# A change to a kernel

A Trainium2 kernel in raw Bass. Each change is traced through the code before it is run; then its result is given, and at the end why.

## The inputs

The reference program's inputs, by name, type and shape:

~~~text
x: float32 [50000, 128]
src: int32 [25000]
dst: int32 [25000]
L0_gnn_W1: float32 [128, 256]
L0_gnn_b1: float32 [256]
L0_gnn_W2: float32 [256, 128]
L0_gnn_b2: float32 [128]
L1_gnn_W_msg: float32 [128, 128]
L1_gnn_b_msg: float32 [128]
L1_gnn_W_att: float32 [256, 1]
L1_gnn_b_att: float32 [1]
L1_gnn_W_ih: float32 [384, 128]
L1_gnn_b_ih: float32 [384]
L1_gnn_W_hh: float32 [384, 128]
L1_gnn_b_hh: float32 [384]
L1_gnn_gamma: float32 [128]
L1_gnn_beta: float32 [128]
~~~

## The kernel

This version passes the check below. Parts that the changes do not touch are left out, as marked.

~~~python
from contextlib import ExitStack
import concourse.bass as bass
import numpy as np
from concourse import mybir
N = 50000
E = 25000
D = 128
P = 128
J = 4
GN = J * P
NG = -(-N // GN)
NP = NG * GN
NT = NG * J
TAIL = N - (NG - 1) * GN
U = 4
KEPT = 54
FREE = NG - KEPT
# ... lines 18 to 31 left out
AD_CHUNKS = [min(P, NT - at) for at in range(0, NT, P)]
# ... lines 33 to 47 left out
        self.cols = cols
# ... lines 49 to 56 left out
class Group:
    def __init__(self, i, c, kept=None, unroll=U):
        self.i, self.c, self.unroll = i, c, unroll
        self.index = i * unroll + c
        self.fixed = isinstance(i, int)
        self.kept = self.index >= FREE if self.fixed else kept
    def slot(self, k):
        return self.c % k
    def done(self):
        return self.i * self.unroll + (self.c + 1)
    def freed(self, k):
        return self.i * self.unroll + (self.c + 1 - k)
    def pairs(self):
        return self.i * (self.unroll // 2) + (self.c + 1) // 2
    def dma(self, k, n=1):
        return self.i * (16 * n * (self.unroll // k)) + 16 * n * (self.c // k + 1)
    def dma_freed(self, k, n=1):
        return self.i * (16 * n * (self.unroll // k)) + 16 * n * (self.c // k)
def groups_of_slot(u, k):
    return len(range(u, NG, k))
def wait_all_dmas(eng, slots, n=1, groups=NG):
    for u, sem in enumerate(slots):
        eng.wait_ge(sem, 16 * n * len(range(u, groups, len(slots))))
def wait(eng, sem, value):
    if isinstance(value, int) and value <= 0:
        return
    eng.wait_ge(sem, value)
def in_register(eng, value):
    return value if isinstance(value, int) else eng.to_reg(value)
def run_pass(eng, step, lag, kept_only=False, unroll=U):
    def at(i, u, kept=None):
        def group_of(stage_lag):
            g = Group(i, u - stage_lag, kept, unroll)
            return None if g.fixed and not (FREE if kept_only else 0) <= g.index < NG else g
        return group_of
    first, border, last = -(-(lag + unroll) // unroll), FREE // unroll, NG // unroll
    if not kept_only:
        for t in range(first * unroll):
            step(at(t // unroll, t % unroll))
        with eng.Fori(first, border) as i:
            for u in range(unroll):
                step(at(i, u, False))
    for t in range(border * unroll, (border + first) * unroll):
        step(at(t // unroll, t % unroll))
    with eng.Fori(border + first, last) as i:
        for u in range(unroll):
# ... lines 103 to 109 stand in the diff
            return ctx.enter_context(nc.sbuf_tensor(name, shape, dt))
        def sem(name):
            return ctx.enter_context(nc.semaphore(name))
        def sems(name, k):
            return [sem(f"{name}{u}") for u in range(k)]
        XP = nc.dram_tensor("XP", [NG, P, J * D], F32).ap()
        G2 = nc.dram_tensor("G2", [NG, P, J * D], F32).ap()
        MT = nc.dram_tensor("MT", [NG, P, J * DM], F32).ap()
        SUM = nc.dram_tensor("SUM", [NG, P, J * D], F32).ap()
        SUMM = nc.dram_tensor("SUMM", [NG, P, J * DM], F32).ap()
        OWN = nc.dram_tensor("OWN", [NG, P, J * D], F32).ap()
        YT = nc.dram_tensor("YT", [NG, P, GN], F32).ap()
# ... lines 122 to 135 stand in the diff
        ones = sb("ones", [P, P])
        after = sb("after", [P, P])
        iota_b = sb("iota_b", [P, BACK + WIDE])
        part_n = sb("part_n", [P, 1])
# ... lines 140 to 155 left out
        DINV = sb("DINV", [P, NT])
        DSQ = sb("DSQ", [P, NT])
# ... lines 158 to 200 left out
        def kept(g, at=0, n=GN):
            return keep[:, bass.ds((g.index - FREE) * GN + at, n)]
        spare = [tile[:].rearrange("p j d -> p (j d)") for tile in gath]
# ... lines 204 to 249 left out
        win_eq = after_steps[:, 0:(W + 1) * P].rearrange("p (w e) -> p w e", w=W + 1)
        first_steps.close()
        pages = several("page", 28, [P, J * DM])[::-1]
        def names(*counts):
# ... lines 254 to 260 stand in the diff
        c_y, c_ad, c_h, c_hn, c_a, c_r, c_z, c_t, (c_sq,) = names(4, 4, 4, 4, 2, 2, 2, 2, 1)
        c_sg = pages[25:27]
        o_h, o_y, o_t, o_o = names(4, 4, 4, 4)
        loaded = sem("loaded")
        w_loaded = sem("w_loaded")
        consts = sem("consts")
        oh_ready = sem("oh_ready")
        oh_used = sem("oh_used")
        steps_ready = sem("steps_ready")
        deg_plus = sem("deg_plus")
        rooted = sem("rooted")
        coarse = sem("coarse")
        c_rows = sem("c_rows")
        starts_sb = sem("starts_sb")
        windows = sem("windows")
        windows_f = sem("windows_f")
        windows_T = sem("windows_T")
        held_steps = sem("held_steps")
        run_steps = sem("run_steps")
        fold_steps = sem("fold_steps")
        dinv_ready = sem("dinv_ready")
        ready = sem("ready")
        dchain = sem("dchain")
        block = ctx.enter_context(nc.Block())
        gen = {k: sem("q_" + k) for k in "tables clear idx colT rows rows2 msg same prod att attd new out place total".split()}
        x_in, s_st = sems("x_in", 4), sems("s_st", 4)
# ... lines 287 to 294 stand in the diff
        h_st, ad_st = sems("h_st", 4), sem("ad_st")
        c_iny, c_ina, h_in = sems("c_iny", 4), sems("c_ina", 4), sems("h_in", 4)
        c_sgs, c_oh, c_agg, c_aT, c_pr, c_pz, c_pi, c_rs, c_zs, c_t1, c_t2, c_ns, c_ds, c_zd, c_hh, c_sqs = (
            sem("c_" + k) for k in "sg oh agg aT pr pz pi rs zs t1 t2 ns d zd hh sqs".split())
        bn_v, bn_r, bn_ok = sem("bn_v"), sem("bn_r"), sem("bn_ok")
        o_iny, o_st = sems("o_iny", 4), sems("o_st", 4)
        o_q, o_tr, o_s6, o_sd, o_dq, o_var, o_root, o_rs, o_oo = (sem("o_" + k) for k in "q tr s6 sd dq var root rs oo".split())
        W_LOADS = 15
        CONSTS = 15
        ROUND = 16 * FREE // 4
        def general_clear(sp, n, table, width, stored):
            flag = sp.value_load(slow_i[0:1, 0:1], min_val=0, max_val=1)
            with sp.If(flag > 0):
                stored()
                with sp.Fori(0, NG) as g:
                    sp.dma_start(table[bass.ds(g, 1)].rearrange("a p n -> (a p) n"), zeros[:, 0:J * width])\
                      .then_inc(gen["clear"], 16)
            stored()
        def general_pool(pool, n, rows, sums, width):
            q = gen
            flag = pool.value_load(slow_i[0:1, 0:1], min_val=0, max_val=1)
            with pool.If(flag > 0):
                pool.wait_ge(q["clear"], 16 * NG * (n + 1))
                last_row = pool.to_reg(NP - 1)
                with pool.Fori(0, ET) as t:
# ... lines 320 to 322 left out
                    pool.indirect_dma_start(e_msg[:, 0:width], None, rows, bass.IndirectOffsetOnAxis(ap=one_src[:, 0:1], axis=0),
                                            bounds_check=last_row, oob_is_err=False).then_inc(q["rows"], 16)
                    pool.indirect_dma_start(e_sum[:, 0:width], None, sums, bass.IndirectOffsetOnAxis(ap=one_tab[:, 0:1], axis=0),
                                            bounds_check=last_row, oob_is_err=False).then_inc(q["rows2"], 16)
                    if n == 2:
                        pool.indirect_dma_start(e_tgt[:, 0:width], None, rows, bass.IndirectOffsetOnAxis(ap=one_tab[:, 0:1], axis=0),
# ... lines 329 to 331 left out
                    pool.indirect_dma_start(sums, bass.IndirectOffsetOnAxis(ap=one_out[:, 0:1], axis=0), e_new[:, 0:width], None,
# ... lines 333 to 341 left out
        def general_tensor(pe, n, width):
            flag = pe.value_load(slow_i[0:1, 0:1], min_val=0, max_val=1)
            q = gen
            with pe.If(flag > 0):
                with pe.Fori(0, ET) as t:
                    pe.wait_ge(q["idx"], t + (n * ET + 1))
                    nc.tensor.transpose(bank[5][:, 0:P], e_col[:], ident[:]).then_inc(q["colT"], 1)
                    pe.wait_ge(q["same"], t + (n * ET + 1))
                    nc.tensor.matmul(bank[6][:, 0:width], e_same[:], e_msg[:, 0:width], start=True, stop=True).then_inc(q["prod"], 1)
        def general_vector(dve, n, width, link):
            flag = dve.value_load(slow_i[0:1, 0:1], min_val=0, max_val=1)
            q = gen
            with dve.If(flag > 0):
                with dve.Fori(0, ET) as t:
# ... lines 356 to 358 left out
                    nc.vector.tensor_scalar(e_col[:], ones[:], e_dstf[:, bass.ds(t, 1)], None, ALU.mult).then_inc(q["idx"], 1)
# ... lines 360 to 368 left out
                    dve.wait_ge(q["rows"], t * 16 + (16 * n * ET + 16))
# ... lines 370 to 388 left out
        def _(sp):
            sp.dma_start(dst_e[:], dst[0:EP].rearrange("(p k) -> p k", p=P)).then_inc(loaded, 16)
            sp.dma_start(src_e[:], src[0:EP].rearrange("(p k) -> p k", p=P)).then_inc(loaded, 16)
            for t, a in ((w1_sb, w1), (wih_sb, wih), (whh_sb, whh), (b1_sb, b1), (bih_sb, bih), (bhh_sb, bhh)):
                sp.dma_start(t[:], a).then_inc(w_loaded, 16)
            sp.dma_start(w2_sb[:], w2.rearrange("(k p) o -> p k o", k=2)).then_inc(w_loaded, 16)
            sp.dma_start(wm_sb[:], wmsg).then_inc(w_loaded, 16)
            sp.dma_start(watt_sb[:, 0:1], watt[0:D]).then_inc(w_loaded, 16)
            sp.dma_start(watt_sb[:, 1:2], watt[D:2 * D]).then_inc(w_loaded, 16)
            sp.dma_start(gb_sb[:, 0:1], gamma).then_inc(w_loaded, 16)
            sp.dma_start(gb_sb[:, 1:2], beta).then_inc(w_loaded, 16)
            sp.dma_start(batt_sb[:, 0:1], batt.partition_broadcast(P)).then_inc(w_loaded, 16)
            sp.dma_start(b2_row[:], b2.partition_broadcast(P)).then_inc(w_loaded, 16)
            sp.dma_start(bm_row[:], bmsg.partition_broadcast(P)).then_inc(w_loaded, 16)
            with sp.Fori(0, KEPT) as i:
                sp.dma_start(keep[:, bass.ds(i * GN, GN)], x[bass.ds(i + FREE, 1)].rearrange("a p n -> (a p) n")).then_inc(kept_in, 16)
            def scale(group_of):
                if (g := group_of(0)) and not g.kept:
                    k = g.slot(4)
                    wait(sp, s_done, g.freed(4))
                    sp.dma_start(s_x[k], group_of_table(x, g)).then_inc(x_in[k], 16)
                if g := group_of(3):
# ... lines 411 to 413 left out
                    if g.kept:
                        wait(sp, s_half, half)
                    sp.dma_start(group_of_table(XP, g), s_o[k]).then_inc(s_st[k], 16)
# ... lines 417 to 427 stand in the diff
                    wait(sp, a_gs, g.done())
                    sp.dma_start(group_of_table(G2, g), a_g[k]).then_inc(a_st[k], 16)
                    wait(sp, a_rs, g.done())
                    sp.dma_start(group_of_table(OWN, g), a_r[k]).then_inc(a_st[k], 16)
            run_pass(sp, conv, 6)
            general_clear(sp, 1, SUM, D, lambda: wait_all_dmas(sp, a_st, 2))
            def norm(group_of):
                if g := group_of(0):
                    k = g.slot(4)
                    wait(sp, n_zz, g.freed(4))
                    if g.fixed and g.index < 4:
                        wait(sp, n_agg, g.index)
                    sp.dma_start(n_r[k], group_of_table(OWN, g)).then_inc(n_in[k], 16)
                if g := group_of(6):
                    k = g.slot(4)
                    wait(sp, n_trc, g.done())
                    sp.dma_start(group_of_table(YT, g), n_T[k]).then_inc(n_yst[k], 16)
                if g := group_of(8):
                    k = g.slot(8)
                    wait(sp, n_mc, g.done())
                    sp.dma_start(group_of_table(MT, g), n_m[k][:]).then_inc(n_mst[k], 16)
                    if not g.kept:
                        wait(sp, n_hk, g.done())
                        sp.dma_start(group_of_table(HN, g), n_h[g.slot(4)]).then_inc(h_st[g.slot(4)], 16)
            run_pass(sp, norm, 8, unroll=8)
            sp.wait_ge(n_ad, 1)
            for q, rows in enumerate(AD_CHUNKS):
                sp.dma_start(ad_rows[q * P:q * P + rows, :], n_r[0][0:rows, q * P:(q + 1) * P]).then_inc(ad_st, 16)
            def stored():
                wait_all_dmas(sp, n_yst)
                wait_all_dmas(sp, n_mst)
                sp.wait_ge(ad_st, 16 * len(AD_CHUNKS))
                wait_all_dmas(sp, h_st, 1, FREE)
            general_clear(sp, 2, SUMM, DM, stored)
            def gru(group_of):
# ... lines 463 to 469 stand in the diff
                    wait(sp, c_ds, g.freed(4))
                    wait(sp, c_pz, g.freed(4))
                    sp.dma_start(c_y[k], group_of_table(YT, g)).then_inc(c_iny[k], 16)
                    if not g.kept:
                        wait(sp, c_t1, g.freed(4))
                        sp.dma_start(c_hn[k], group_of_table(HN, g)).then_inc(h_in[k], 16)
                if (g := group_of(7)) and not g.kept:
                    k = g.slot(4)
                    wait(sp, c_hh, g.done())
                    sp.dma_start(group_of_table(HT, g), c_h[k]).then_inc(h_st[k], 16)
            run_pass(sp, gru, 7)
            wait_all_dmas(sp, h_st, 2, FREE)
            sp.wait_ge(c_sqs, NG)
            def final(group_of):
                if g := group_of(0):
                    k = g.slot(4)
                    wait(sp, o_tr, g.freed(4))
                    if not g.kept:
                        wait(sp, o_q, g.freed(4))
                        sp.dma_start(o_h[k], group_of_table(HT, g)).then_inc(h_in[k], 16)
                    sp.dma_start(o_y[k], group_of_table(YT, g)).then_inc(o_iny[k], 16)
                if g := group_of(9):
                    k = g.slot(4)
                    wait(sp, o_oo, g.done())
                    sp.dma_start(group_of_table(out, g), o_o[k]).then_inc(o_st[k], 16)
            run_pass(sp, final, 9, unroll=8)
            wait_all_dmas(sp, o_st)
        @block.gpsimd
        def _(pool):
# ... lines 499 to 501 left out
            nc.gpsimd.iota(bound_c[:, 0:1], [[0, 1]], base=FAST_COLS[0][0], channel_multiplier=GN, **exact).then_inc(consts, 1)
            nc.gpsimd.iota(bound_c[:, 1:2], [[0, 1]], base=FAST_COLS[1][0], channel_multiplier=GN, **exact).then_inc(consts, 1)
            nc.gpsimd.iota(bound_c[:, 2:3], [[0, 1]], base=FAST_COLS[2][0], channel_multiplier=GN, **exact).then_inc(consts, 1)
            nc.gpsimd.iota(bound_r[:, 0, :], [[GN, NG]], base=FAST_COLS[0][0], channel_multiplier=0, **exact).then_inc(consts, 1)
            nc.gpsimd.iota(bound_r[:, 1, :], [[GN, NG]], base=FAST_COLS[1][0], channel_multiplier=0, **exact).then_inc(consts, 1)
            nc.gpsimd.iota(bound_r[:, 2, :], [[GN, NG]], base=FAST_COLS[2][0], channel_multiplier=0, **exact).then_inc(consts, 1)
# ... lines 508 to 520 left out
            for w in range(W):
                nc.gpsimd.indirect_dma_start(c_row[0:NG, w, :], None, dst[0:EP].rearrange("(a b) -> a b", b=ET),
                                             bass.IndirectOffsetOnAxis(ap=coarse_i[0:NG, w:w + 1], axis=0)).then_inc(c_rows, 16)
            pool.wait_ge(starts_sb, 1)
            for arr, win in ((src, win_src), (dst, win_dst)):
                flat = arr.rearrange("(a b) -> a b", b=1)
                for w in range(W):
                    nc.gpsimd.indirect_dma_start(win[0:NG, w, :], None, flat,
                                                 bass.IndirectOffsetOnAxis(ap=start_i[0:NG, w:w + 1], axis=0)).then_inc(windows, 16)
            def gathers(n, rows, sums, sums_by_row, width, used_rows, stored):
                flag = pool.value_load(slow_i[0:1, 0:1], min_val=0, max_val=1)
                with pool.If(flag < 1):
                    last_row = pool.to_reg(NP - 1)
                    stored()
                    for index in range(NG):
                        g = Group(index // U, index % U)
                        k = g.slot(4)
                        wait(pool, used_rows, g.freed(4))
                        for w in range(W):
                            at = w * NG + index
                            nc.gpsimd.indirect_dma_start(gath[k][:, w, 0:width], None, rows,
                                                         bass.IndirectOffsetOnAxis(ap=ROWI[:, at:at + 1], axis=0),
# ... lines 543 to 547 left out
                general_pool(pool, n, rows, sums_by_row, width)
                with pool.If(flag > 0):
                    for index in range(NG):
                        g = Group(index // U, index % U)
                        k = g.slot(4)
                        wait(pool, used_rows, g.freed(4))
                        nc.gpsimd.dma_start(gath[k][:, :, 0:width],
                                            sums[index].rearrange("p (j d) -> p j d", d=width)).then_inc(landed[k], 16)
# ... lines 556 to 559 left out
            def conv_rows_stored():
                wait_all_dmas(pool, a_st, 2)
                pool.wait_ge(a_agg, NG)
            def norm_rows_stored():
                wait_all_dmas(pool, n_yst)
# ... lines 565 to 570 stand in the diff
            pool.wait_ge(bn_ok, 2)
            for index in range(NG):
                g = Group(index // 8, index % 8, unroll=8)
                k = g.slot(4)
                if not g.kept:
                    wait(pool, h_in[k], g.dma(4) + ROUND)
                wait(pool, o_tr, g.freed(4))
                nc.gpsimd.tensor_scalar(o_t[k], kept(g) if g.kept else o_h[k], bn[:, 5:6], bn[:, 6:7],
                                        ALU.mult, ALU.add).then_inc(o_q, 1)
        @block.scalar
        def _(act):
# ... lines 582 to 593 left out
            act.wait_ge(dinv_ready, 1)
            act.wait_ge(kept_in, 16 * KEPT)
            def scale(group_of):
                if g := group_of(0):
                    k = g.slot(4)
                    if g.fixed and g.index == U - 1:
# ... lines 600 to 602 left out
                    if g.kept:
                        wait(act, s_half, g.freed(4) - FREE)
                    nc.scalar.activation(scl[k][:], DINV[:, bass.ds(g.index * J, J)], ACT.Copy).then_inc(s_dd, 1)
                    if not g.kept:
                        wait(act, x_in[k], g.dma(4))
                    wait(act, s_st[k], g.dma_freed(4))
                    wait(act, s_dd, g.done())
                    for j in range(3 if g.kept else 0, J):
                        own = slice(j * D, (j + 1) * D)
                        last = nc.scalar.activation(s_o[k][:, own], kept(g, j * D, D) if g.kept else s_x[k][:, own],
                                                    ACT.Copy, scale=scl[k][:, j:j + 1])
                    last.then_inc(s_done, 1)
# ... lines 615 to 625 stand in the diff
                    wait(act, a_hid, g.done())
# ... lines 627 to 643 stand in the diff
                    k = g.slot(4)
                    wait(act, n_var, g.done())
                    nc.scalar.activation(st_q[k][:], st_v[k][:], ACT.Sqrt, bias=eps_sb[:, 0:1], scale=1.0 / D).then_inc(n_root, 1)
                if g := group_of(3):
# ... lines 648 to 650 left out
                    for j in range(J):
                        last = nc.scalar.activation(n_m[g.slot(8)][:, j * DM:j * DM + D], n_z[k][:, j * D:(j + 1) * D], ACT.Identity,
                                                    bias=st_m[k][:, j:j + 1], scale=st_r[k][:, j:j + 1])
                    last.then_inc(n_yy, 1)
                if g := group_of(5):
# ... lines 656 to 659 left out
                    nc.scalar.activation(n_T[k], bank[2 + g.slot(2)][:], ACT.Copy).then_inc(n_trc, 1)
                if g := group_of(7):
                    k = g.slot(4)
                    wait(act, n_hn, g.done())
                    if not g.kept:
                        wait(act, h_st[k], g.dma_freed(4))
                    nc.scalar.activation(kept(g) if g.kept else n_h[k], bank[6 + g.slot(2)][:], ACT.Copy).then_inc(n_hk, 1)
            run_pass(act, norm, 7, unroll=8)
            act.wait_ge(n_zz, NG)
            act.wait_ge(n_adt, 1)
            nc.scalar.activation(n_r[0], bank[3][:], ACT.Copy).then_inc(n_ad, 1)
# ... lines 671 to 675 left out
            def gru(group_of, mode):
# ... lines 677 to 685 left out
                if g := group_of(2):
# ... lines 687 to 689 left out
                    nc.scalar.activation(c_a[k], bank[k][:], ACT.Copy).then_inc(c_aT, 1)
# ... lines 691 to 695 left out
                if g := group_of(0):
                    k = g.slot(4)
                    wait(act, c_ina[k], g.dma(4))
                    wait(act, landed[k], mode.gathered(2, g))
# ... lines 700 to 704 left out
                if g := group_of(5):
# ... lines 706 to 709 left out
                    nc.scalar.activation(c_sq[:, 0:n], kept(g, 0, n) if g.kept else c_h[k], ACT.Square,
                                         accum_out=hsq[:, bass.ds(g.index, 1)]).then_inc(c_sqs, 1)
# ... lines 712 to 721 left out
            def final(group_of):
                if (g := group_of(3)) and g.c % 2:
                    k = g.slot(8) // 2
                    wait(act, o_var, g.pairs())
                    nc.scalar.activation(p_q[k][:], p_v[k][:], ACT.Sqrt, bias=eps_sb[:, 0:1], scale=1.0 / D).then_inc(o_root, 1)
# ... lines 727 to 737 left out
        def _(dve):
# ... lines 739 to 753 left out
            def one_hots(n):
# ... lines 755 to 757 left out
                def one_hot_pairs(made, parts, width, pairs):
                    return nc.vector.tensor_tensor(made[:, slot, 0:pairs], col_h[:, 0:width, :].unsqueeze(1).to_broadcast([P, pairs, width, 2]),
                                                   parts[:, at:at + pairs, :].unsqueeze(2).to_broadcast([P, pairs, width, 2]), ALU.is_equal)
# ... lines 761 to 775 left out
            for w in range(W):
                link(nc.vector.scalar_tensor_tensor(c_less[q], c_rowf[q, w, :], bound_c[q, w:w + 1], ones[q, 0:1].to_broadcast([NG, ET]),
# ... lines 778 to 786 left out
            dve.wait_ge(deg_plus, 1)
            link(nc.vector.reciprocal(DINV[:], root[:]))
            link(nc.vector.tensor_tensor(t_a[:], DINV[:], DINV[:], ALU.mult))
            link(nc.vector.tensor_tensor(t_b[:], t_a[:], deg[:], ALU.mult))
# ... lines 791 to 797 stand in the diff
                link(nc.vector.tensor_scalar(tmp, of, 7, J - 1, ALU.logical_shift_right, ALU.bitwise_and))
                link(nc.vector.tensor_tensor(to, to, tmp, ALU.bitwise_or))
                link(nc.vector.tensor_scalar(tmp, of, 9, 9, ALU.logical_shift_right, ALU.logical_shift_left))
                link(nc.vector.tensor_tensor(to, to, tmp, ALU.bitwise_or))
            def per_window(col):
                return col[q].unsqueeze(2).to_broadcast([NG, W, P])
# ... lines 804 to 844 left out
            table_row(e_src[:], src_e[:], hi_i[:])
            table_row(e_dst[:], dst_e[:], hi_i[:])
            nc.vector.tensor_copy(e_rowf[:], e_dst[:])
            link(nc.vector.tensor_copy(e_dstf[:], dst_e[:]))
# ... lines 849 to 854 stand in the diff
                    wait(dve, s_dd, g.done())
                    wait(dve, s_st[k], g.dma_freed(4))
                    for j in range(3):
                        last = nc.vector.tensor_scalar(s_o[k][:, j * D:(j + 1) * D], kept(g, j * D, D),
# ... lines 859 to 861 left out
            link(nc.vector.reciprocal(win_wd[q], win_q[q]))
            link(nc.vector.tensor_tensor(win_run[q], win_wd[q], win_wd[q], ALU.mult))
            link(nc.vector.tensor_tensor(win_run[q], win_run[q], win_deg[q], ALU.mult))
            link(nc.vector.tensor_scalar(win_run[q], win_run[q], -0.5, 1.5, ALU.mult, ALU.add))
            nc.vector.tensor_tensor(win_wd[q], win_wd[q], win_run[q], ALU.mult).then_inc(run_steps, 1)
            dve.wait_ge(run_steps, 4)
            link(nc.vector.tensor_copy(WD[:, 0:WT], bank[7][:, 0:WT]))
            dve.wait_ge(kept_in, 16 * KEPT)
            run_pass(dve, scale, 0, kept_only=True)
            flag = dve.value_load(slow_i[0:1, 0:1], min_val=0, max_val=1)
            with dve.If(flag > 0):
                nc.vector.tensor_copy(LOC[:], part_n[:, 0:1].to_broadcast([P, J * NG])).then_inc(gen["tables"], 1)
                nc.vector.tensor_copy(WD[:].rearrange("p (j g) -> p j g", j=J), DINV[:].rearrange("p (g j) -> p j g", j=J))\
# ... lines 875 to 878 left out
            row_b2 = b2_row[:].unsqueeze(1).to_broadcast([P, J, D])
            def by_tile(rows):
                return rows.rearrange("p (j d) -> p j d", j=J)
            def both_ways(step, lag, unroll=U):
                flag = dve.value_load(slow_i[0:1, 0:1], min_val=0, max_val=1)
                with dve.If(flag < 1):
                    run_pass(dve, lambda group_of: step(group_of, FAST), lag, unroll=unroll)
                with dve.If(flag > 0):
                    run_pass(dve, lambda group_of: step(group_of, SLOW), lag, unroll=unroll)
# ... lines 888 to 922 stand in the diff
                if g := group_of(2):
                    k = g.slot(4)
                    wait(dve, n_in[k], g.dma(4))
# ... lines 926 to 928 left out
                if g := group_of(0):
                    wait(dve, n_agg, g.freed(2))
                    for w, shift in enumerate(mode.shifts):
                        last = nc.vector.tensor_scalar(onehot[g.slot(2)][:, w * mode.wide:(w + 1) * mode.wide],
                                                       iota_b[:, BACK - shift:BACK - shift + mode.wide],
                                                       column(LOC, g, w), column(WD, g, w), ALU.is_equal, ALU.mult)
                    last.then_inc(n_oh, 1)
                if g := group_of(8):
# ... lines 937 to 939 left out
                    nc.vector.tensor_copy(AD_ALL[:, bass.ds(g.index * J, J)], both[:, :, 1:2].rearrange("p j a -> p (j a)"))
                    nc.vector.tensor_tensor(by_tile(n_m[g.slot(8)][:])[:, :, D:DM], both,
                                            batt_sb[:].unsqueeze(1).to_broadcast([P, J, 2]), ALU.add).then_inc(n_mc, 1)
# ... lines 943 to 953 left out
            def normaliser(g, e, s6, sd, rooted_, dq, var, rs):
# ... lines 955 to 959 left out
                if g:
                    k = g.slot(4)
                    wait(dve, s6, g.done())
                    part = [st6[k][:, :, n:n + 1].rearrange("p j a -> p (j a)") for n in range(6)]
                    nc.vector.tensor_tensor(st_d[k][:], part[1], part[4], ALU.subtract).then_inc(sd, 1)
                    nc.vector.tensor_tensor(st_s[k][:], part[1], part[4], ALU.add)
                    nc.vector.tensor_tensor(st_v[k][:], part[2], part[5], ALU.add)
# ... lines 967 to 970 left out
                    wait(dve, dq, e.done())
                    nc.vector.tensor_tensor(st_m[k][:], st_m[k][:], st_r[k][:], ALU.mult).then_inc(rs, 1)
                if g:
# ... lines 974 to 980 stand in the diff
            wait_all_dmas(dve, n_mst)
            wait_all_dmas(dve, h_st, 1, FREE)
            dve.wait_ge(n_hk, NG)
            def gru(group_of, mode):
                if g := group_of(1):
                    wait(dve, c_sgs, g.done())
                    wait(dve, c_agg, g.freed(2))
                    for w, (at, n) in enumerate(mode.cols):
# ... lines 989 to 992 left out
                if g := group_of(3):
                    k = g.slot(2)
                    wait(dve, c_rs, g.done())
                    if not g.kept:
                        wait(dve, h_in[g.slot(4)], g.dma(4))
                    nc.vector.scalar_tensor_tensor(c_t[k], kept(g) if g.kept else c_hn[g.slot(4)], bhh_sb[:, 2:3], c_r[k],
# ... lines 999 to 1002 left out
                if g := group_of(4):
# ... lines 1004 to 1010 left out
                    if not g.kept:
                        wait(dve, h_st[g.slot(4)], g.dma_freed(4) + ROUND)
                        wait(dve, c_sqs, g.freed(4))
                    n = TAIL if g.fixed and g.index == NG - 1 else GN
                    if n < GN:
                        nc.vector.tensor_tensor(kept(g, n, GN - n), c_r[k][:, n:GN], c_t[k][:, n:GN], ALU.add)
                    h = kept(g, 0, n) if g.kept else c_h[g.slot(4)]
                    nc.vector.scalar_tensor_tensor(h, c_r[k][:, 0:n], 1.0, c_t[k][:, 0:n], ALU.mult, ALU.add,
                                                   accum_out=hsum[:, bass.ds(g.index, 1)]).then_inc(c_hh, 1)
            both_ways(gru, 4)
# ... lines 1021 to 1034 left out
            def final(group_of):
# ... lines 1036 to 1051 left out
                if g:
# ... lines 1053 to 1055 left out
                    part = [pst6[k][:, :, n:n + 1].rearrange("p j a -> p (j a)") for n in range(6)]
                    nc.vector.tensor_tensor(p_d[k][:], part[1], part[4], ALU.subtract).then_inc(o_sd, 1)
# ... lines 1058 to 1071 left out
        def _(pe):
# ... lines 1073 to 1077 left out
            for n in range(BATCHES + 1):
# ... lines 1079 to 1081 left out
                for b in range(tested):
                    for c in range(2):
                        last = nc.tensor.matmul(bank[0][:, 0:NT], oh_lo[:, slot, b, :, c], oh_hi[:, slot, b, :, c],
                                                start=n == 0 and b + c == 0, stop=n == BATCHES and b == pairs - 1 and c == 1,
                                                skip_group_check=True)
                if tested < pairs:
                    pe.wait_ge(steps_ready, n + 1)
                for b in range(tested, pairs):
                    for c in range(2):
                        last = nc.tensor.matmul(bank[2][:, 0:NT + 1], oh_lo[:, slot, b, :, c], step_hi[:, slot, 2 * (b - tested) + c, 0:NT + 1],
                                                start=n == 0 and b == tested and c == 0, stop=n == BATCHES - 1 and b == pairs - 1 and c == 1,
                                                skip_group_check=True)
# ... lines 1094 to 1101 left out
            for win, b in ((win_sf, 3), (win_loc, 4)):
                for w in range(W):
                    last = nc.tensor.transpose(bank[b][:, w * NG:(w + 1) * NG], win[0:NG, w, :], ident[0:NG, 0:NG])
            last.then_inc(windows_T, 1)
            pe.wait_ge(fold_steps, 2)
            nc.tensor.transpose(bank[1][:, 0:D], wa_sb[:], ident[:]).then_inc(fold_steps, 1)
            pe.wait_ge(fold_steps, 4)
            nc.tensor.matmul(bank[6][:, 0:3 * D], waT_sb[:], wih_sb[:], start=True, stop=True).then_inc(fold_steps, 1)
            pe.wait_ge(run_steps, 3)
# ... lines 1111 to 1116 stand in the diff
            def both_ways(step, lag, unroll=U):
                flag = pe.value_load(slow_i[0:1, 0:1], min_val=0, max_val=1)
                with pe.If(flag < 1):
                    run_pass(pe, lambda group_of: step(group_of, FAST), lag, unroll=unroll)
                with pe.If(flag > 0):
                    run_pass(pe, lambda group_of: step(group_of, SLOW), lag, unroll=unroll)
# ... lines 1123 to 1138 stand in the diff
                    wait(pe, a_trc, g.done())
                    wait(pe, a_relu, g.freed(2))
                    for h in range(2):
                        last = nc.tensor.matmul(bank[2 + 2 * k + h][:], w1_sb[:, h * P:(h + 1) * P], a_T[k], start=True, stop=True)
                    last.then_inc(a_hid, 1)
                if g := group_of(3):
                    k = g.slot(2)
                    wait(pe, a_relu, g.done())
                    wait(pe, a_gs, g.freed(2))
                    for j in range(J):
                        for h, rows in enumerate((a_h0, a_h1)):
                            last = nc.tensor.matmul(bank[6 + k][:, j * D:(j + 1) * D], rows[k][:, j * P:(j + 1) * P],
                                                    w2_sb[:, h, :], start=(h == 0), stop=(h == 1))
                    last.then_inc(a_out, 1)
            both_ways(conv, 3)
            pe.wait_ge(a_gs, NG)
            general_tensor(pe, 1, D)
            def norm(group_of, mode):
                if g := group_of(0):
# ... lines 1158 to 1160 left out
                    wait(pe, landed[g.slot(4)], mode.gathered(1, g))
                    for j, parts in enumerate(mode.parts):
                        for i, (w, at) in enumerate(parts):
                            first = w * mode.wide + at
# ... lines 1165 to 1167 left out
                if g := group_of(4):
# ... lines 1169 to 1171 left out
                    for j in range(J):
                        last = nc.tensor.transpose(bank[2 + k][:, j * P:(j + 1) * P], n_m[g.slot(8)][:, j * DM:j * DM + D], ident[:])
# ... lines 1174 to 1191 left out
            def gru(group_of, mode):
                if g := group_of(3):
                    k = g.slot(2)
                    y, a = c_y[g.slot(4)], c_a[k]
                    wait(pe, c_iny[g.slot(4)], g.dma(4))
# ... lines 1197 to 1205 left out
                if g := group_of(1):
# ... lines 1207 to 1209 left out
                    wait(pe, landed[g.slot(4)], mode.gathered(2, g))
                    for w, (at, n) in enumerate(mode.cols):
# ... lines 1212 to 1214 left out
            both_ways(gru, 3)
            for gates in (c_aT, c_rs, c_t1, c_t2, c_zs):
                pe.wait_ge(gates, NG)
            def final(group_of):
                if g := group_of(1):
                    k = g.slot(4)
                    out_bank = bank[g.slot(8)]
                    wait(pe, o_iny[k], g.dma(4))
                    wait(pe, o_oo, g.freed(8))
                    for part in (o_y, o_t):
                        if part is o_t:
                            wait(pe, o_q, g.done())
                        for j in range(J):
                            tile = slice(j * P, (j + 1) * P)
                            last = nc.tensor.matmul(out_bank[:, tile], part[k][:, tile], ident[:], is_transpose=True,
                                                    start=part is o_y and j == 0, stop=part is o_t and j == J - 1,
# ... lines 1231 to 1250 stand in the diff
        "gamma": columns(a["gamma"]), "beta": columns(a["beta"]),
    }
    nc = bacc.Bacc("TRN2", target_bir_lowering=False, num_devices=1)
    args = [nc.dram_tensor(f"in_{k}", arrays[k].shape, mybir.dt.from_np(arrays[k].dtype), kind="ExternalInput").ap() for k in _INS]
    result = nc.dram_tensor("out_y", [NG, P, J * D], F32, kind="ExternalOutput").ap()
    build_gnn(nc, *args, result)
    r = run_bass_kernel_spmd(nc, [{f"in_{k}": np.ascontiguousarray(arrays[k]) for k in _INS}], core_ids=[0])
    y = r.results[0]["out_y"].reshape(NG, P, J, D).transpose(0, 2, 1, 3).reshape(NP, D)
    return np.ascontiguousarray(y[:N])
~~~

## The check

Each version is built for the chip and then run in the instruction-level simulator with its race detector on. The run must end, and the outputs must be finite and agree with the reference within bounds. A version can fail by a data race, a semaphore race, a deadlock, NaN or inf, wrong values, a read of memory that it has not written, or a refusal by the build. The simulator fills memory that was never written with NaN and refuses most reads of bytes that still belong to an earlier tile.

## Change 1, to the kernel above

~~~diff
--- before.py
+++ after.py
@@ -103,7 +103,7 @@
             step(at(i, u, True))
     for t in range(last * unroll, NG + lag):
         step(at(t // unroll, t % unroll))
-def build_gnn(nc, x, src, dst, w1, b1, w2, b2, wmsg, bmsg, watt, batt, wih, bih, whh, bhh, gamma, beta, out):
+def build_gnn(nc, x, xT, src, dst, w1, b1, w2, b2, wmsg, bmsg, watt, batt, wih, bih, whh, bhh, gamma, beta, out):
     ctx = ExitStack()
     with ctx:
         def sb(name, shape, dt=F32):
@@ -122,14 +122,18 @@
         HT = nc.dram_tensor("HT", [FREE, P, GN], F32).ap()
         HN = nc.dram_tensor("HN", [FREE, P, GN], F32).ap()
         AD = nc.dram_tensor("AD", [NG, J, P], F32).ap()
+        DQ = nc.dram_tensor("DQ", [NG, J, P], F32).ap()
         xp_rows = XP.rearrange("g p (j d) -> (g p j) d", d=D)
         g2_rows = G2.rearrange("g p (j d) -> (g p j) d", d=D)
         mt_rows = MT.rearrange("g p (j d) -> (g p j) d", d=DM)
         ad_rows = AD.rearrange("g j p -> (g j) p")
+        dq_rows = DQ.rearrange("g j p -> (g j) p")
         sum_rows = SUM.rearrange("g p (j d) -> (g p j) d", d=D)
         summ_rows = SUMM.rearrange("g p (j d) -> (g p j) d", d=DM)
         def group_of_table(table, g):
             return table[bass.ds(g.index, 1)].rearrange("a p n -> (a p) n")
+        def row_of_group(table, g):
+            return table[bass.ds(g.index, 1)].rearrange("a j p -> a (j p)").to_broadcast([P, GN])
         bank = [ctx.enter_context(nc.psum_tensor(f"bank{b}", [P, 512], F32)) for b in range(8)]
         bank_r, bank_n, bank_z = (bank[2], bank[6]), (bank[5], bank[7]), (bank[3], bank[4])
         ident = sb("ident", [P, P])
@@ -254,7 +258,7 @@
             left = iter(pages)
             return [[next(left)[:, 0:GN] for _ in range(n)] for n in counts]
         s_x, s_o = names(4, 4)
-        a_x, a_xb, a_s, a_T, a_h0, a_h1, a_g, a_r = names(4, 4, 2, 2, 2, 2, 4, 4)
+        a_x, a_xb, a_t, a_T, a_h0, a_h1, a_g, a_r, a_xt, a_dq = names(4, 4, 2, 2, 2, 2, 4, 4, 2, 2)
         n_r, n_z, n_T, n_h = names(4, 4, 4, 4)
         n_m = pages[18:26]
         AD_ALL = DSQ
@@ -287,8 +291,9 @@
         s_dd, s_done, s_half, kept_in = sem("s_dd"), sem("s_done"), sem("s_half"), sem("kept_in")
         landed = sems("landed", 4)
         a_st = sems("a_st", 4)
-        a_oh, a_agg, a_xbs, a_scaled, a_trc, a_hid, a_relu, a_out, a_gs, a_rs = (
-            sem("a_" + k) for k in "oh agg xb scaled trc hid relu out g r".split())
+        a_oh, a_agg, a_xbs, a_own, a_trc, a_hid, a_relu, a_out, a_gs, a_rs = (
+            sem("a_" + k) for k in "oh agg xb own trc hid relu out g r".split())
+        a_xin, dq_st = sems("a_xin", 2), sem("dq_st")
         n_in, n_yst, n_mst = sems("n_in", 4), sems("n_yst", 4), sems("n_mst", 8)
         n_oh, n_agg, n_zz, n_s6, n_sd, n_dq, n_var, n_root, n_rs, n_yy, n_tr, n_trc, n_mm, n_mc, n_adt, n_ad, n_hn, n_hk = (
             sem("n_" + k) for k in "oh agg zz s6 sd dq var root rs yy tr trc mm mc adt ad hn hk".split())
@@ -417,11 +422,16 @@
             run_pass(sp, scale, 3)
             sp.wait_ge(ready, 1)
             general_clear(sp, 0, SUM, D, lambda: wait_all_dmas(sp, s_st))
+            sp.wait_ge(dq_st, 16 * len(AD_CHUNKS))
             def conv(group_of):
+                if g := group_of(0):
+                    k = g.slot(2)
+                    wait(sp, a_own, g.freed(2))
+                    sp.dma_start(a_xt[k], group_of_table(xT, g)).then_inc(a_xin[k], 16)
+                    sp.dma_start(a_dq[k], row_of_group(DQ, g)).then_inc(a_xin[k], 16)
                 if (g := group_of(0)) and not g.kept:
                     k = g.slot(4)
-                    wait(sp, a_xbs, g.freed(4))
-                    wait(sp, a_scaled, g.index if g.fixed and g.index < 4 else g.freed(4))
+                    wait(sp, a_xbs, g.index if g.fixed and g.index < 4 else g.freed(4))
                     sp.dma_start(a_x[k], group_of_table(x, g)).then_inc(x_in[k], 16)
                 if g := group_of(6):
                     k = g.slot(4)
@@ -463,7 +473,7 @@
                 if g := group_of(0):
                     k = g.slot(4)
                     wait(sp, c_sgs, g.index if g.fixed and g.index < 4 else g.freed(4))
-                    sp.dma_start(c_ad[k], AD[bass.ds(g.index, 1)].rearrange("a j p -> a (j p)").to_broadcast([P, GN]))\
+                    sp.dma_start(c_ad[k], row_of_group(AD, g))\
                       .then_inc(c_ina[k], 16)
                 if g := group_of(2):
                     k = g.slot(4)
@@ -565,6 +575,10 @@
                 wait_all_dmas(pool, n_mst)
                 pool.wait_ge(n_agg, NG)
             pool.wait_ge(ready, 1)
+            pool.wait_ge(dinv_ready, 4)
+            for part, rows in enumerate(AD_CHUNKS):
+                nc.gpsimd.dma_start(dq_rows[part * P:part * P + rows, :], spare[3][0:rows, part * P:(part + 1) * P]).then_inc(dq_st, 16)
+            pool.wait_ge(dq_st, 16 * len(AD_CHUNKS))
             gathers(0, xp_rows, SUM, sum_rows, D, a_agg, scaled_rows_stored)
             gathers(1, g2_rows, SUM, sum_rows, D, n_agg, conv_rows_stored)
             gathers(2, mt_rows, SUMM, summ_rows, DM, c_agg, norm_rows_stored)
@@ -615,11 +629,6 @@
             run_pass(act, scale, 0)
             wait_all_dmas(act, s_st)
             def conv(group_of):
-                if g := group_of(2):
-                    k = g.slot(2)
-                    wait(act, a_agg, g.done())
-                    wait(act, a_hid, g.freed(2))
-                    nc.scalar.activation(a_T[k], bank[k][:], ACT.Copy).then_inc(a_trc, 1)
                 if g := group_of(3):
                     k = g.slot(2)
                     wait(act, a_out, g.freed(2))
@@ -627,17 +636,16 @@
                     for h, rows in enumerate((a_h0, a_h1)):
                         last = nc.scalar.activation(rows[k], bank[2 + 2 * k + h][:], ACT.Relu, bias=b1_sb[:, h:h + 1])
                     last.then_inc(a_relu, 1)
-                if g := group_of(0):
-                    k = g.slot(2)
-                    if not g.kept:
-                        wait(act, x_in[g.slot(4)], g.dma(4) + ROUND)
-                    wait(act, a_agg, g.freed(2))
+                if g := group_of(4):
+                    k = g.slot(4)
+                    wait(act, a_out, g.done())
+                    wait(act, a_st[k], g.dma_freed(4, 2))
                     for j in range(J):
                         own = slice(j * D, (j + 1) * D)
-                        last = nc.scalar.activation(a_s[k][:, own], kept(g, j * D, D) if g.kept else a_x[g.slot(4)][:, own],
-                                                    ACT.Copy, scale=DSQ[:, bass.ds(g.index * J + j, 1)])
-                    last.then_inc(a_scaled, 1)
-            run_pass(act, conv, 3)
+                        last = nc.scalar.activation(a_g[k][:, own], bank[6 + g.slot(2)][:, own], ACT.Copy,
+                                                    scale=DINV[:, bass.ds(g.index * J + j, 1)])
+                    last.then_inc(a_gs, 1)
+            run_pass(act, conv, 4)
             wait_all_dmas(act, a_st, 2)
             def norm(group_of):
                 if g := group_of(2):
@@ -791,7 +799,7 @@
             link(nc.vector.tensor_scalar(t_a[:], t_b[:], -0.5, 1.5, ALU.mult, ALU.add))
             nc.vector.tensor_tensor(DINV[:], DINV[:], t_a[:], ALU.mult).then_inc(dinv_ready, 1)
             dve.wait_ge(dinv_ready, 1)
-            nc.vector.tensor_tensor(DSQ[:], DINV[:], DINV[:], ALU.mult)
+            nc.vector.tensor_tensor(DSQ[:], DINV[:], DINV[:], ALU.mult).then_inc(dinv_ready, 1)
             dve.wait_ge(windows, 16 * 2 * W)
             def table_row(to, of, tmp):
                 link(nc.vector.tensor_scalar(to, of, P - 1, 2, ALU.bitwise_and, ALU.logical_shift_left))
@@ -849,6 +857,10 @@
             for rows in (*gath, zeros, e_msg, e_sum, e_tgt):
                 nc.vector.memset(rows[:], 0.0)
             nc.vector.memset(e_att[:], 0.0).then_inc(ready, 1)
+            dve.wait_ge(dinv_ready, 3)
+            for part, rows in enumerate(AD_CHUNKS):
+                last = nc.vector.tensor_copy(spare[3][0:rows, part * P:(part + 1) * P], bank[2][0:rows, part * P:(part + 1) * P])
+            last.then_inc(dinv_ready, 1)
             def scale(group_of):
                 if g := group_of(0):
                     k = g.slot(4)
@@ -888,35 +900,40 @@
             def column(table, g, w):
                 return table[:, bass.ds(g.index + w * NG, 1)]
             def conv(group_of, mode):
+                if g := group_of(2):
+                    k = g.slot(2)
+                    wait(dve, a_own, g.done())
+                    wait(dve, a_agg, g.done())
+                    wait(dve, a_hid, g.freed(2))
+                    nc.vector.tensor_tensor(a_T[k], bank[k][:], a_t[k], ALU.add).then_inc(a_trc, 1)
                 if g := group_of(0):
                     wait(dve, a_agg, g.freed(2))
                     for w, (at, n) in enumerate(mode.cols):
                         last = nc.vector.tensor_scalar(onehot[g.slot(2)][:, at:at + n], iota_b[:, BACK:BACK + n],
                                                        column(LOC, g, w), column(WD, g, w), ALU.is_equal, ALU.mult)
                     last.then_inc(a_oh, 1)
-                if g := group_of(4):
-                    k = g.slot(4)
-                    wait(dve, a_out, g.done())
-                    wait(dve, a_st[k], g.dma_freed(4, 2))
-                    nc.vector.tensor_tensor(by_tile(a_g[k]), by_tile(bank[6 + g.slot(2)][:]),
-                                            DINV[:, bass.ds(g.index * J, J)].unsqueeze(2).to_broadcast([P, J, D]),
-                                            ALU.mult).then_inc(a_gs, 1)
+                if g := group_of(1):
+                    k = g.slot(2)
+                    wait(dve, a_xin[k], g.dma(2, 2))
+                    wait(dve, a_trc, g.freed(2))
+                    nc.vector.tensor_tensor(a_t[k], a_xt[k], a_dq[k], ALU.mult).then_inc(a_own, 1)
                 if g := group_of(1):
                     k = g.slot(4)
                     if not g.kept:
                         wait(dve, x_in[k], g.dma(4) + ROUND)
                     wait(dve, a_rs, g.freed(4))
                     nc.vector.tensor_tensor(by_tile(a_xb[k]), by_tile(kept(g) if g.kept else a_x[k]), row_b2, ALU.add).then_inc(a_xbs, 1)
-                if g := group_of(4):
+                if g := group_of(5):
                     k = g.slot(4)
                     wait(dve, a_xbs, g.done())
                     wait(dve, a_gs, g.done())
+                    wait(dve, a_st[k], g.dma_freed(4, 2))
                     for j in range(J):
                         own = slice(j * D, (j + 1) * D)
                         last = nc.vector.scalar_tensor_tensor(a_r[k][:, own], a_g[k][:, own], DINV[:, bass.ds(g.index * J + j, 1)],
                                                               a_xb[k][:, own], ALU.mult, ALU.add)
                     last.then_inc(a_rs, 1)
-            both_ways(conv, 4)
+            both_ways(conv, 5)
             general_vector(dve, 1, D, link)
             wait_all_dmas(dve, a_st, 2)
             def norm(group_of, mode):
@@ -974,7 +991,6 @@
                     k = g.slot(4)
                     wait(dve, sd, g.i * (2 * g.unroll) + (2 * g.c + 2))
                     nc.vector.scalar_tensor_tensor(st_v[k][:], st_d[k][:], D / 4.0, st_v[k][:], ALU.mult, ALU.add).then_inc(var, 1)
-            dve.wait_ge(a_scaled, NG)
             both_ways(norm, 8, unroll=8)
             general_vector(dve, 2, DM, link)
             wait_all_dmas(dve, n_yst)
@@ -1111,6 +1127,10 @@
             for w in range(W):
                 last = nc.tensor.transpose(bank[7][:, w * NG:(w + 1) * NG], win_wd[0:NG, w, :], ident[0:NG, 0:NG])
             last.then_inc(run_steps, 1)
+            pe.wait_ge(dinv_ready, 2)
+            for part, rows in enumerate(AD_CHUNKS):
+                last = nc.tensor.transpose(bank[2][0:rows, part * P:(part + 1) * P], DSQ[:, part * P:part * P + rows], ident[:])
+            last.then_inc(dinv_ready, 1)
             pe.wait_ge(fold_steps, 6)
             pe.wait_ge(ready, 1)
             general_tensor(pe, 0, D)
@@ -1123,16 +1143,12 @@
             def conv(group_of, mode):
                 if g := group_of(1):
                     k = g.slot(2)
-                    wait(pe, a_scaled, g.done())
                     wait(pe, a_trc, g.freed(2))
-                    for j in range(J):
-                        nc.tensor.matmul(bank[k][:, j * P:(j + 1) * P], a_s[k][:, j * D:(j + 1) * D], ident[:], is_transpose=True,
-                                         start=(j == 0), stop=False, skip_group_check=True)
                     wait(pe, a_oh, g.done())
                     wait(pe, landed[g.slot(4)], mode.gathered(0, g))
                     for w, (at, n) in enumerate(mode.cols):
                         last = nc.tensor.matmul(bank[k][:, at:at + n], gath[g.slot(4)][:, w, 0:D], onehot[k][:, at:at + n],
-                                                start=False, stop=(w == len(mode.cols) - 1), skip_group_check=True)
+                                                start=True, stop=True)
                     last.then_inc(a_agg, 1)
                 if g := group_of(2):
                     k = g.slot(2)
@@ -1231,20 +1247,21 @@
                                                     skip_group_check=True)
                     last.then_inc(o_tr, 1)
             run_pass(pe, final, 1, unroll=8)
-_INS = ["x", "src", "dst", "W1", "b1", "W2", "b2", "W_msg", "b_msg", "W_att", "b_att", "W_ih", "b_ih", "W_hh", "b_hh", "gamma", "beta"]
+_INS = ["x", "xT", "src", "dst", "W1", "b1", "W2", "b2", "W_msg", "b_msg", "W_att", "b_att", "W_ih", "b_ih", "W_hh", "b_hh", "gamma", "beta"]
 def kernel(**inputs):
     import concourse.bacc as bacc
     from concourse.bass_utils import run_bass_kernel_spmd
     a = {k.split("gnn_")[-1]: np.asarray(v) for k, v in inputs.items()}
     x = np.zeros((NP, D), a["x"].dtype)
     x[:N] = a["x"]
+    xT = np.ascontiguousarray(x.reshape(NG, GN, D).transpose(0, 2, 1))
     x = np.ascontiguousarray(x.reshape(NG, J, P, D).transpose(0, 2, 1, 3)).reshape(NG, P, J * D)
     src, dst = np.zeros(EL, a["src"].dtype), np.full(EL, PAD_DST, a["dst"].dtype)
     src[:E], dst[:E] = a["src"], a["dst"]
     def columns(v):
         return np.ascontiguousarray(v.reshape(-1, P).T)
     arrays = {
-        "x": x, "src": src, "dst": dst, "W1": a["W1"], "b1": columns(a["b1"]), "W2": a["W2"], "b2": a["b2"],
+        "x": x, "xT": xT, "src": src, "dst": dst, "W1": a["W1"], "b1": columns(a["b1"]), "W2": a["W2"], "b2": a["b2"],
         "W_msg": a["W_msg"], "b_msg": a["b_msg"], "W_att": a["W_att"], "b_att": a["b_att"],
         "W_ih": np.ascontiguousarray(a["W_ih"].T), "b_ih": columns(a["b_ih"]),
         "W_hh": np.ascontiguousarray(a["W_hh"].T), "b_hh": columns(a["b_hh"]),
~~~

### Trace

1. The hunks, in order.
- The signature gains `xT`.
- New DRAM table `DQ` [NG, J, P], view `dq_rows`, helper `row_of_group`.
- Conv pages: `a_s` becomes `a_t`; `a_xt` and `a_dq` are added, two each.
- Semaphores: `a_scaled` becomes `a_own`; `a_xin` (2) and `dq_st` are new.
- SP conv: waits on `dq_st`, loads `a_xt` and `a_dq`; the `a_x` load now waits on `a_xbs` only.
- SP gru: the same access pattern, now through the helper.
- Pool: after `dinv_ready` 4, stores `spare[3]` into `dq_rows`.
- ACT conv: loses the `a_T` copy and the `a_s` scaling; gains `a_g` from `bank[6 + slot]`; lag 4.
- DVE: `DSQ` increments `dinv_ready`; copies `bank[2]` to `spare[3]`.
- DVE conv: gains `a_T` and `a_t`, loses `a_g`; `a_r` moves to lag 5.
- DVE: `wait_ge(a_scaled, NG)` is removed.
- PE: transposes `DSQ` into `bank[2]`.
- PE conv: the own-row transposes go; the gather matmuls get `start=True, stop=True`.
- Host: `xT` of shape [NG, D, GN].

2. Sizes. NG = ceil(50000/512) = 98, NT = 392, FREE = 44, `AD_CHUNKS` = [128, 128, 128, 8]. Conv pages go from 24 to 28 of the 28 in `pages`, so `names` does not run dry. With `s_x` on pages 0-3 and `s_o` on 4-7, the new names land as follows: `a_t` 8-9, `a_T` 10-11, `a_g` 16-19, `a_r` 20-23, `a_xt` 24-25, `a_dq` 26-27.

3. The `dinv_ready` chain: 1 is `DINV` (DVE), 2 is `DSQ` (DVE, behind `dve.wait_ge(dinv_ready, 1)`), 3 is the PE transposes behind a wait for 2, and 4 is the DVE copies behind a wait for 3. Each increment is behind the previous one, so each value has one source.

4. Can that chain close a cycle? In program order PE reaches the `DSQ` transposes only after two printed lines:
- `pe.wait_ge(run_steps, 3)`
- the `win_wd` transposes, ending `last.then_inc(run_steps, 1)`

On DVE the new `dve.wait_ge(dinv_ready, 3)` sits right after `memset(e_att[:], 0.0).then_inc(ready, 1)`. The question is whether DVE still owes an increment of `run_steps` below 4 after that point.

5. After the new wait, DVE runs `reciprocal(win_wd[q], win_q[q])`, three refining steps, and `tensor_tensor(win_wd[q], win_wd[q], win_run[q], ALU.mult).then_inc(run_steps, 1)`. It then does `dve.wait_ge(run_steps, 4)` and copies `WD` from `bank[7]`.

PE's transposes read `win_wd` and write `bank[7]`, and their increment follows a wait for 3. So it is the fourth, the one `dve.wait_ge(run_steps, 4)` needs before reading `bank[7]`. The DVE increment on the finished `win_wd` is issued before that wait for 4. It is therefore among the first three, and it is the one PE must have before it reads `win_wd`: the third.

The lines that give increments 1 and 2 are left out. A fifth increment that replaced the DVE one would leave PE's read of `win_wd` unordered in the passing kernel, so the count holds.

6. The cycle, step by step:
- DVE stands at `wait_ge(dinv_ready, 3)` with the value at 2.
- Value 3 comes only from PE's `DSQ` transposes.
- PE stands earlier, at `wait_ge(run_steps, 3)`, with the value at 2 at most.
- Value 3 of `run_steps` comes from a DVE instruction placed after the DVE wait.

Both waits are on the engines' own instruction streams, and no other engine increments `dinv_ready`. Pool then blocks at `dinv_ready` 4, and SP at `dq_st` 64. The cycle holds on every schedule.

7. Is anything faulty before the cycle closes? The only changed instruction executed before it is the `DSQ` product, which gains an increment. `act.wait_ge(dinv_ready, 1)` and `dve.wait_ge(dinv_ready, 1)` wait for 1. The second increment is issued behind DVE's own wait for 1, so the first increment always meets them. ACT's wait may run with the value at 2, but increment 1 still precedes increment 2. Nothing new touches memory before the stall.

8. Can the build refuse something?
- The last transpose has input `DSQ[:, 384:392]`, shape [128, 8], and output `bank[2][0:8, 384:512]`, shape [8, 128], fp32, inside one bank.
- `a_T` has one PSUM input, `bank[k]`, and one SBUF input, which the Trainium skill's page "PSUM — Partial Sum Buffer" allows on VectorE.
- ACT's `Copy` from PSUM with a register-offset `scale` column is a per-partition fp32 pointer scalar, of the form the removed `DSQ` line had.
- The pool DMA goes SBUF to DRAM with the same dtype.
- `row_of_group` repeats the source only.
- Semaphores grow by three.

No printed operand is illegal.

9. The places beyond the stall, briefly. `spare[3]` is `gath[3]`. DVE's `memset` of `gath` and the new copies into it are two writes on one engine with no semaphore between them. The copies do wait on `dinv_ready` 3; whether that carries an order from the memset's completion is not traced here, so this is noted as a possible race. Pool waits for `dq_st` 64 before the gathers overwrite `gath[3]`, which closes that side. The last reader of the earlier `bank[2]` contents is in lines left out.

10. Conv semaphores. `a_xin[k]` gets two DMAs per group, and `g.dma(2, 2)` gives 32 for groups 0 and 1, 64 for group 2 and 96 for group 4 (i=1, c=0: 64 + 32). These match. For group 97 (i=24, c=1) it gives 24·64 + 32 = 1568 = 49·32. The reload of slot k waits for `a_own` at `freed(2)`, and the rewrite of `a_t[k]` waits for `a_trc` at `freed(2)`. ACT's `a_g[k]` waits for `a_st[k]` at `dma_freed(4, 2)`, which includes the `a_r` store behind `a_rs`, so DVE's read of `a_g` is covered.

11. The removed block. `a_scaled` ordered the first `a_x` loads: `a_x[0]` shares page 0 with `s_x[0]`, and for group 0 the wait value is 0. The `s_st` wait in `general_clear` stands before it on SP, so the scale pass has ended. `dve.wait_ge(a_scaled, NG)` guarded `AD_ALL = DSQ` against ACT's reads. The remaining reader is PE's transpose, which is ordered by `dinv_ready` 3.

12. PE's `start=True` on each window clears the bank's written bits but not its data. Disjoint `mode.cols` would come out right, while overlapping ones would overwrite, and columns left uncovered would now be read unwritten, since the transposes that filled all 512 are gone. The definition of `FAST_COLS` is left out, so this stays open, and it lies after the stall.

13. Weighing. The cycle of step 6, DVE on `dinv_ready` 3 against PE on `run_steps` 3, is certain and arises in the setup, before any new copy, DMA or matmul executes. The possible race on `gath[3]` and the open question on `mode.cols` come later and should never be reached. The forecast is a deadlock.

Verdict before the run: it deadlocks (chance of passing: 3 in 100).

### Result

The version deadlocked.

~~~text
DeadlockException: Deadlock detected!
simulate(): machine quiescent with 29 timeline(s) still parked — deadlock:
  core 0 I-18395: parked on SemWait { wait: SyncWait { sync_type: semaphore, id: 115, ant_name: Some("run_steps"), wait_mode: sem_ge_imm, wait_value: Some(3), wait_reg: None }, receive_overhead_ns: 29 }
  core 0 I-192: parked on SemWait { wait: SyncWait { sync_type: semaphore, id: 145, ant_name: Some("s_half"), wait_mode: sem_ge_imm, wait_value: Some(1), wait_reg: None }, receive_overhead_ns: 0 }
  core 0 I-23875: parked on SemWait { wait: SyncWait { sync_type: semaphore, id: 145, ant_name: Some("s_half"), wait_mode: sem_ge_reg, wait_value: None, wait_reg: Some("Activation_tmp_4860") }, receive_overhead_ns: 4 }
  core 0 I-2392: parked on SemWait { wait: SyncWait { sync_type: semaphore, id: 117, ant_name: Some("dinv_ready"), wait_mode: sem_ge_imm, wait_value: Some(4), wait_reg: None }, receive_overhead_ns: 8 }
[cut]
~~~

## Trying a fix

Step 6 found it: I-18395 waits for `run_steps` 3, and I-2392 for `dinv_ready` 4. The `spare[3]` copies must follow DVE's `run_steps` work. Another printed self-wait: at conv step 5, group 4's `a_xbs` needs `a_rs` 1, issued later in that step; `a_rs` must precede it.

~~~diff
--- before.py
+++ after.py
@@ -858,8 +858,4 @@
                 nc.vector.memset(rows[:], 0.0)
             nc.vector.memset(e_att[:], 0.0).then_inc(ready, 1)
-            dve.wait_ge(dinv_ready, 3)
-            for part, rows in enumerate(AD_CHUNKS):
-                last = nc.vector.tensor_copy(spare[3][0:rows, part * P:(part + 1) * P], bank[2][0:rows, part * P:(part + 1) * P])
-            last.then_inc(dinv_ready, 1)
             def scale(group_of):
                 if g := group_of(0):
@@ -879,4 +875,8 @@
             dve.wait_ge(run_steps, 4)
             link(nc.vector.tensor_copy(WD[:, 0:WT], bank[7][:, 0:WT]))
+            dve.wait_ge(dinv_ready, 3)
+            for part, rows in enumerate(AD_CHUNKS):
+                last = nc.vector.tensor_copy(spare[3][0:rows, part * P:(part + 1) * P], bank[2][0:rows, part * P:(part + 1) * P])
+            last.then_inc(dinv_ready, 1)
             dve.wait_ge(kept_in, 16 * KEPT)
             run_pass(dve, scale, 0, kept_only=True)
@@ -918,10 +918,4 @@
                     wait(dve, a_trc, g.freed(2))
                     nc.vector.tensor_tensor(a_t[k], a_xt[k], a_dq[k], ALU.mult).then_inc(a_own, 1)
-                if g := group_of(1):
-                    k = g.slot(4)
-                    if not g.kept:
-                        wait(dve, x_in[k], g.dma(4) + ROUND)
-                    wait(dve, a_rs, g.freed(4))
-                    nc.vector.tensor_tensor(by_tile(a_xb[k]), by_tile(kept(g) if g.kept else a_x[k]), row_b2, ALU.add).then_inc(a_xbs, 1)
                 if g := group_of(5):
                     k = g.slot(4)
@@ -934,4 +928,10 @@
                                                               a_xb[k][:, own], ALU.mult, ALU.add)
                     last.then_inc(a_rs, 1)
+                if g := group_of(1):
+                    k = g.slot(4)
+                    if not g.kept:
+                        wait(dve, x_in[k], g.dma(4) + ROUND)
+                    wait(dve, a_rs, g.freed(4))
+                    nc.vector.tensor_tensor(by_tile(a_xb[k]), by_tile(kept(g) if g.kept else a_x[k]), row_b2, ALU.add).then_inc(a_xbs, 1)
             both_ways(conv, 5)
             general_vector(dve, 1, D, link)
~~~

DVE can now supply `run_steps` 3 before waiting for PE's `dinv_ready` 3, and each conv step releases the `a_xb` slot before refilling it. Both cycles open, with every semaphore count unchanged. The moved copies also likely stand behind waits made by `link`, which order them after the memsets. The main remaining risks are the left-out readers of `bank[2]` and the left-out `mode.cols`, which likely cover the bank disjointly. A pass is more likely than not. Chance of passing: 77 in 100.

The patched version passed the check.

The passing run confirms that the patched order ends with right values and no reported race; it was not run on a chip. The patch cures the fault and keeps every part of the change, and `DQ` is only filled later in the setup. The swap of `a_xb` and `a_r` was not run alone, so the run does not prove it needed. The guesses about `link`, `bank[2]` and `mode.cols` rested on left-out lines.

## Why change 1 failed

The deciding rule is that a wait can pass only if its increment does not stand behind another wait that depends on it. It comes from program order: a wait in an engine's stream holds back every later instruction of that engine. Before the change DVE had no wait on PE's `DSQ` transposes there, so it reached its `run_steps` increment freely.

The same rule covers one engine alone. An increment that comes later in the stream cannot release a wait. The old `a_r` block stood at lag 4, so the `a_rs` count was reached one pass step before `a_xb` needed it. Lag 5 moved it into the same step, below the wait.

A chip would hang too (not run): the Trainium skill's page "Debugging Trainium Hangs" names unsatisfiable semaphore waits as a cause of hangs.

The trace in hindsight. Steps 5 and 6 decided it. Step 5 rested on left-out lines for `run_steps` 1 and 2; the parked wait for 3 supports it. The printed part of the message does not show DVE's own wait for `dinv_ready` 3; that half of the cycle is read from the code.

One clause of step 6 does not hold: "SP at `dq_st` 64". SP stops earlier, in `scale`, at `wait(sp, s_half, half)`, likely I-192 with value 1.

Step 10 missed the later self-wait on `a_rs`, which the failing run never reached.

Step 9's race is not reported in the patched version, where the copies follow `dve.wait_ge(run_steps, 4)`. Step 12 rested on the unprinted `FAST_COLS`; `start=True` stays in the patched version, which settles it for the simulated input only.

To carry over. When a raw Bass change inserts a wait into one engine's stream, or moves a block to a later lag, list every wait that the incrementing engine must pass before its increment. Then check that none of those waits is fed, directly or through the waits of other engines, by an instruction placed after the waiting one.
